# A change to a kernel

A Trainium2 kernel in Tile for eight cores. Each change is traced through the code before it is run; then its result is given, and at the end why.

## The inputs

From the reference program:

~~~python
kernel_name = 'mk_xattn_ffn_d1_seqx_r8_5b2e82'
~~~

The reference program's inputs, by name, type and shape, before any split over the cores:

~~~text
x: bfloat16 [16, 128, 128]
ctx_1024: bfloat16 [16, 128, 128]
L0_xattn_Wq: bfloat16 [128, 128]
L0_xattn_bq: bfloat16 [128]
L0_xattn_Wk: bfloat16 [128, 128]
L0_xattn_bk: bfloat16 [128]
L0_xattn_Wv: bfloat16 [128, 128]
L0_xattn_bv: bfloat16 [128]
L0_xattn_Wo: bfloat16 [128, 128]
L0_xattn_bo: bfloat16 [128]
L0_ffn_w1: bfloat16 [4, 128, 512]
L0_ffn_b1: bfloat16 [4, 512]
L0_ffn_w2: bfloat16 [4, 512, 128]
L0_ffn_b2: bfloat16 [4, 128]
L0_ffn_wr: bfloat16 [128, 4]
L0_ffn_br: bfloat16 [4]
~~~

## The kernel

This version passes the check below.

~~~python
import numpy as np
import concourse.bass as bass
import concourse.tile as tile
from concourse import mybir
from concourse.libnrt import PhysicalAddress, get_dma_mask_from_physical, logical_to_physical_core_id
BF = mybir.dt.bfloat16
F32 = mybir.dt.float32
ALU = mybir.AluOpType
ACT = mybir.ActivationFunctionType
AX = mybir.AxisListType
ET = mybir.EngineType
R8 = float(1.0 / np.sqrt(8.0))
EPS = 1e-5
def _bf16_terms(x, n):
    r = []
    for _ in range(n):
        b = np.float32(np.sqrt(max(x, 0.0)))
        b = (b.view(np.uint32) & np.uint32(0xFFFF0000)).view(np.float32)
        r.append(float(b))
        x -= float(b) ** 2
    return r
EPS3 = _bf16_terms(128 * EPS, 3)
def input_shard_spec():
    sh = (("core_a", "core_b", "hbm"), None, None)
    return {"x": sh, "ctx_1024": sh}
def _bc(ap, axis, n):
    a = ap.unsqueeze(axis)
    shape = list(a.shape)
    shape[axis] = n
    return a.broadcast_to(shape)
def kernel(tc, ins, outs):
    nc = tc.nc
    out = outs[0]
    g = lambda n: ins[n]
    with (
        tc.sbuf_pool(name="sb", bufs=1) as sb,
        tc.psum_pool(name="ps", bufs=2) as ps,
    ):
        with tc.manual_schedule(engines={ET.Activation, ET.DVE, ET.PE, ET.SP, ET.Pool}):
            o_sb = body(tc, nc, g, sb, ps)
        got = nc.dram_tensor("gathered", [8, 2, 128, 128], BF, kind="Internal")
        mark = nc.dram_tensor("mark", [1, 1], BF, kind="Internal")
        halves = [got[:, b, :, :] for b in range(2)]
        res = out[:, :, :].rearrange("(r b) s d -> b r s d", b=2)
        with tc.collective(replica_groups=[list(range(8))], shared_outs=halves, sems=2) as cc:
            for arm in tc.SwitchCoreId([ET.Pool, ET.SP]):
                rank = arm.logical % 8
                root = [logical_to_physical_core_id(arm.logical - rank + r, arm.node_id_4, trn_type="TRN2") for r in range(8)]
                to = PhysicalAddress.from_phys(root[0], node_id=arm.node_id_4)
                mask = get_dma_mask_from_physical(int(arm) % 128, root[0])
                for b in range(2):
                    cc.remote_dma(got[rank, b, :, :], o_sb[b][:], remote_sem=cc.sems[b], pid=to.pnc, routing_id=to.rid, dma_engine_mask=mask)
                if rank == 0:
                    nc.sync.dma_start(out=mark[:, :], in_=o_sb[1][0:1, 0:1])
                    for b in range(2):
                        total = sum(get_dma_mask_from_physical(p, root[0]).bit_count() for p in root)
                        cc.wait_inc(cc.sems[b], total, acquire=[halves[b]])
                        nc.sync.dma_start(out=res[b], in_=halves[b])
def body(tc, nc, g, sb, ps):
    V, S, PE, GP = nc.vector, nc.scalar, nc.tensor, nc.gpsimd
    def T(shape, name, dt=BF):
        return sb.tile(shape, dt, name=name)
    def P(tag, name, dt=F32):
        return ps.tile([128, 512 if dt == F32 else 1024], dt, name=name, tag=tag)
    def mm(o, l, r, start=False, stop=True):
        PE.matmul(o, l, r, start=start, stop=stop, skip_group_check=True)
    x_sb, c_sb = T([128, 2, 128], "x_sb"), T([128, 2, 128], "c_sb")
    wq, wk, wv, wo = (T([128, 128], n) for n in ("wq", "wk", "wv", "wo"))
    w1, w2 = T([128, 4, 512], "w1"), T([128, 4, 4, 128], "w2")
    w1r, w1c = T([128, 4, 512], "w1r"), T([128, 4, 512], "w1c")
    wr, wrr, wrd = T([128, 4], "wr"), T([128, 4], "wrr"), T([128, 4], "wrd", F32)
    wrh, wrl = T([128, 4], "wrh"), T([128, 4], "wrl")
    bqk = T([128, 2], "bqk")
    bor, xb = T([128, 128], "bor"), T([128, 2, 128], "xb", F32)
    epr = T([128, 4], "epr")
    b1T = T([128, 4, 4], "b1T")
    b2p, bvp = T([128, 128], "b2p"), T([128, 128], "bvp")
    D = nc.sync.dma_start
    D(out=wq[:], in_=g("L0_xattn_Wq")[:, :])
    S.dma_start(out=c_sb[:], in_=g("ctx_1024")[:, :, :].rearrange("b s d -> s b d"))
    D(out=x_sb[:], in_=g("x")[:, :, :].rearrange("b s d -> s b d"))
    S.dma_start(out=wk[:], in_=g("L0_xattn_Wk")[:, :])
    D(out=bqk[:, 1:2], in_=g("L0_xattn_bk")[:].unsqueeze(1))
    D(out=bqk[:, 0:1], in_=g("L0_xattn_bq")[:].unsqueeze(1))
    S.preload_act_table_set("natural_log_exp_and_others")
    sh = T([128, 160], "sh")
    ident = sh[:, 15:143]
    blk = T([128, 16], "blk")
    msk = T([128, 16, 32], "msk")
    kte, kto = T([128, 2, 144], "kte"), T([128, 2, 144], "kto")
    row0p = T([128, 144], "row0p")
    row0 = row0p[:, 15:143]
    cTp = T([128, 2, 144], "cTp")
    cT = cTp[:, :, 15:143]
    gb, gbp = T([128, 4, 4], "gb"), T([128, 16, 4], "gbp")
    nmk = T([128, 4, 4, 4], "nmk")
    one, cen = T([128, 4], "one"), T([128, 128], "cen")
    lg = T([128, 2, 8], "lg", F32)
    mhalf, eps, ve = T([128, 1], "mhalf", F32), T([128, 1], "eps", F32), T([128, 2], "ve", F32)
    zz = T([128, 128], "zz")
    xT2 = T([128, 2, 128], "xT2")
    V.memset(zz[:], 0.0)
    V.memset(sh[:], 0.0)
    V.memset(blk[:], 1.0)
    V.memset(msk[:], 0.0)
    V.memset(eps[:], EPS)
    V.memset(kte[:], 0.0)
    V.memset(kto[:], 0.0)
    V.memset(bvp[:], 0.0)
    V.memset(row0p[:], 0.0)
    V.memset(row0p[0:1, 15:143], 1.0)
    V.memset(cTp[:], 0.0)
    V.memset(xT2[:], 1.0)
    GP.affine_select(out=sh[:], in_=sh[:], pattern=[[-1, 160]], compare_op=ALU.not_equal, fill=1.0, base=15, channel_multiplier=1)
    GP.affine_select(out=blk[:], in_=blk[:], pattern=[[-8, 16]], compare_op=ALU.is_ge, fill=0.0, base=0, channel_multiplier=1)
    GP.affine_select(out=blk[:], in_=blk[:], pattern=[[8, 16]], compare_op=ALU.is_ge, fill=0.0, base=7, channel_multiplier=-1)
    GP.affine_select(out=msk[:], in_=msk[:], pattern=[[-1, 16], [0, 32]], compare_op=ALU.is_ge, fill=-1.0e30, base=0, channel_multiplier=1)
    GP.memset(one[:], 1.0)
    GP.memset(nmk[:], 1.0)
    GP.affine_select(out=nmk[:], in_=nmk[:], pattern=[[1, 4], [0, 4], [-1, 4]], compare_op=ALU.not_equal, fill=0.0, base=0, channel_multiplier=0)
    GP.tensor_scalar(out=cen[:], in0=ident, scalar1=-1.0 / 128, scalar2=None, op0=ALU.add)
    blkq = T([128, 16], "blkq")
    GP.tensor_scalar(out=blkq[:], in0=blk[:], scalar1=bqk[:, 0:1], scalar2=R8, op0=ALU.mult, op1=ALU.mult)
    GP.memset(mhalf[:], -0.5)
    GP.memset(wrl[:], 0.0)
    GP.memset(lg[:], -1.0e30)
    GP.memset(b2p[:], 0.0)
    GP.memset(epr[:], 0.0)
    for i, e in enumerate(EPS3):
        GP.memset(epr[0:1, i:i + 1], e)
    D(out=wv[:], in_=g("L0_xattn_Wv")[:, :])
    D(out=bvp[0:1, :], in_=g("L0_xattn_bv")[:].unsqueeze(0))
    w1d = g("L0_ffn_w1")[:, :, :].rearrange("e d h -> d e h")
    w1rd = g("L0_ffn_w1")[:, 127, :].unsqueeze(0).broadcast_to([128, 4, 512])
    D(out=wo[:], in_=g("L0_xattn_Wo")[:, :])
    D(out=bor[:], in_=g("L0_xattn_bo")[:].unsqueeze(0).broadcast_to([128, 128]))
    D(out=w1[:, 0:2, :], in_=w1d[:, 0:2, :])
    D(out=w1r[:, 0:2, :], in_=w1rd[:, 0:2, :])
    D(out=w1[:, 2:4, :], in_=w1d[:, 2:4, :])
    D(out=w1r[:, 2:4, :], in_=w1rd[:, 2:4, :])
    with nc.allow_non_contiguous_dma("2048 biases"):
        D(out=b1T[:], in_=g("L0_ffn_b1")[:, :].rearrange("e (p j) -> p e j", j=4))
    D(out=w1c[127:128, :, :], in_=g("L0_ffn_b1")[:, :].unsqueeze(0))
    D(out=w2[:], in_=g("L0_ffn_w2")[:, :, :].rearrange("e (h j) d -> h e j d", j=4))
    D(out=wr[:], in_=g("L0_ffn_wr")[:, :])
    D(out=wrr[:], in_=g("L0_ffn_wr")[127, :].unsqueeze(0).broadcast_to([128, 4]))
    D(out=wrh[127:128, :], in_=g("L0_ffn_br")[:].unsqueeze(0))
    D(out=b2p[0:4, :], in_=g("L0_ffn_b2")[:, :])
    ws = T([128, 1], "ws", F32)
    wqc = T([128, 128], "wqc")
    V.tensor_reduce(out=ws[:], in_=wq[:], axis=AX.X, op=ALU.add)
    V.scalar_tensor_tensor(out=wqc[:], in0=ws[:].broadcast_to([128, 128]), scalar=-1.0 / 128, in1=wq[:], op0=ALU.mult, op1=ALU.add)
    xT = T([128, 2, 128], "xT")
    wkT, wvT, wqT = (T([128, 128], n) for n in ("wkT", "wvT", "wqT"))
    woTb = T([128, 257], "woTb")
    woT = woTb[:, 0:256].rearrange("p (c d) -> p c d", c=2)
    boc = woTb[:, 256:257]
    st1 = T([128, 2, 6], "st1", F32)
    mv1 = T([128, 2, 2], "mv1", F32)
    ln1 = T([128, 2], "ln1", F32)
    std1, rst1 = T([128, 2], "std1", F32), T([128, 2], "rst1", F32)
    dmy = P("o", "dmy")
    def warm(n, t):
        for _ in range(n):
            mm(t[:, 384:512], zz[:], zz[:], start=True)
    warm(23, dmy)
    cT_p = P("tr", "cT_p", BF)
    for b in range(2):
        PE.transpose(cT_p[:, b * 128:(b + 1) * 128], c_sb[:, b, :], ident)
    V.tensor_copy(cT, cT_p[:, 0:256].rearrange("p (b s) -> p b s", b=2))
    wq_p = P("tr", "wq_p", BF)
    PE.transpose(wq_p[:, 0:128], wqc[:], ident)
    S.copy(wqT[:], wq_p[:, 0:128])
    xT_p = P("o", "xT_p", BF)
    for b in range(2):
        PE.transpose(xT_p[:, b * 128:(b + 1) * 128], x_sb[:, b, :], ident)
    V.tensor_copy(xT[:].rearrange("p b s -> p (b s)"), xT_p[:, 0:256])
    wk_p = P("o", "wk_p", BF)
    PE.transpose(wk_p[:, 0:128], wk[:], ident)
    S.copy(wkT[:], wk_p[:, 0:128])
    for b in range(2):
        V.bn_stats(out=st1[:, b, :], in_=x_sb[:, b, :])
    q_p, k_p = [P("s", "q_p0"), P("s", "q_p1")], [P("h", "k_p0e"), P("h", "k_p0o"), P("o", "k_p1")]
    qT = T([128, 2, 128], "qT")
    warm(3, q_p[0])
    mm(q_p[0][:, 0:128], wqT[:], xT[:, 0, :], start=True)
    for i in range(2):
        mm(k_p[i][:, 0:128], wkT[:], cTp[:, 0, 15:143], start=True)
    mm(k_p[2][:, 0:128], wkT[:], cTp[:, 1, 15:143], start=True)
    mm(q_p[1][:, 0:128], wqT[:], xT[:, 1, :], start=True)
    V.tensor_scalar(out=kte[:, 0, 15:143], in0=k_p[0][:, 0:128], scalar1=bqk[:, 1:2], scalar2=None, op0=ALU.add)
    for b in range(2):
        V.bn_aggr(out=mv1[:, b, :], in_=st1[:, b, :])
    S.mul(qT[:, 0, :], q_p[0][:, 0:128], R8)
    S.activation(kte[:, 1, 15:143], k_p[2][:, 0:128], ACT.Identity, bias=bqk[:, 1:2])
    S.activation(kto[:, 0, 14:142], k_p[1][:, 0:128], ACT.Identity, bias=bqk[:, 1:2])
    pr = [T([128, 16, 128], f"pr{b}") for b in range(2)]
    sc = [None, None]
    def qk_mul(b, r, u0, n, eng=V):
        base = (kte, kto)[r][:, b, 2 * u0:2 * u0 + 128]
        src = bass.AP(tensor=base.tensor, offset=base.offset, ap=[base.ap[0], [2, n], [1, 128]])
        o = pr[b][:].rearrange("p (u r) s -> p r u s", r=2)[:, r, u0:u0 + n, :]
        eng.tensor_tensor(out=o, in0=_bc(qT[:, b, :], 1, n), in1=src, op=ALU.mult)
    def qk_mm(b, r, u0, n):
        if sc[b] is None:
            sc[b] = P("s", f"sc{b}")
        for u in range(u0, u0 + n):
            w = 2 * u + r
            mm(sc[b][:, w * 16:w * 16 + 16], pr[b][:, w, :], blk[:], start=(w == 0), stop=False)
    dg = T([128, 2, 128], "dg")
    kb = T([128, 32], "kb")
    kbw = T([128, 2, 256], "kbw")
    v = T([128, 2, 128], "v")
    cbo = T([128, 1], "cbo", F32)
    def w1_sub(eng, e, lo=0, hi=512):
        eng.tensor_tensor(out=w1c[0:127, e, lo:hi], in0=w1[0:127, e, lo:hi], in1=w1r[0:127, e, lo:hi], op=ALU.subtract)
    def wr_sub():
        GP.tensor_tensor(out=wrd[0:127, :], in0=wr[0:127, :], in1=wrr[0:127, :], op=ALU.subtract)
        GP.tensor_copy(wrh[0:127, :], wrd[0:127, :])
        GP.tensor_tensor(out=wrl[0:127, :], in0=wrd[0:127, :], in1=wrh[0:127, :], op=ALU.subtract)
    qk_mul(0, 0, 0, 8)
    qk_mul(0, 1, 0, 4)
    kb_p = P("tr", "kb_p")
    kbw_p = P("o", "kbw_p")
    def kbw_ev(b):
        S.copy(kbw[:, b, :].rearrange("p (w h) -> p w h", h=16), kbw_p[:].rearrange("p (w b h) -> p b w h", b=2, h=16)[:, b])
    vs = [T([128, 4, 128], f"vs{b}") for b in range(2)]
    vs_p = [None, None]
    bv_dh = bvp[:].rearrange("o (h d) -> o d h", d=8)
    def vs_bias(b, tag, w0, w1_):
        if vs_p[b] is None:
            vs_p[b] = P(tag, f"vs_p{b}")
        for w in range(w0, w1_):
            mm(vs_p[b][:, w * 128:(w + 1) * 128], row0p[:, w:w + 128], bv_dh, start=(w == 0), stop=False)
    def vs_mm(b):
        for w in range(4):
            mm(vs_p[b][:, w * 128:(w + 1) * 128], cTp[:, b, w:w + 128], wvT[:])
    def vs_ev(b):
        S.copy(vs[b][:].rearrange("p w c -> p (w c)"), vs_p[b][:])
    def fill(n, t):
        for _ in range(n):
            mm(t[:, 384:512], zz[:], zz[:])
    mm(kbw_p[:], ident, msk[:].rearrange("p w c -> p (w c)"), start=True, stop=False)
    mm(kb_p[:, 0:16], kte[:, 0, 15:143], blkq[:], start=True, stop=False)
    mm(kb_p[:, 16:32], kte[:, 1, 15:143], blkq[:])
    S.activation(ln1[:], mv1[:, :, 1], ACT.Ln, bias=eps[:])
    S.copy(kb[:], kb_p[:, 0:32])
    S.activation(std1[:], ln1[:], ACT.Exp, scale=0.5)
    wv_p = P("h", "wv_p", BF)
    PE.transpose(wv_p[:, 0:128], wv[:], ident)
    for w in range(16):
        mm(kbw_p[:, w * 32:(w + 1) * 32], sh[:, w:w + 128], kb[:], stop=(w == 15))
    S.mul(qT[:, 1, :], q_p[1][:, 0:128], R8)
    S.activation(kto[:, 1, 14:142], k_p[2][:, 0:128], ACT.Identity, bias=bqk[:, 1:2])
    V.tensor_scalar(out=dg[:, 0, :], in0=ident, scalar1=std1[:, 0:1], scalar2=None, op0=ALU.mult)
    qk_mul(0, 1, 4, 4)
    S.copy(wvT[:].rearrange("p (d h) -> p h d", d=8), wv_p[:, 0:128].rearrange("p (h d) -> p h d", d=8))
    wop = T([128, 128], "wop")
    GP.tensor_copy(wop[:].rearrange("o (d h) -> o d h", d=8), wo[:].rearrange("o (h d) -> o d h", d=8))
    GP.tensor_tensor(out=xb[:], in0=x_sb[:], in1=_bc(bor[:], 1, 2), op=ALU.add)
    qk_mul(1, 1, 4, 4, GP)
    w1_sub(GP, 0)
    kbw_ev(0)
    qk_mul(1, 0, 0, 8)
    qk_mm(0, 0, 0, 8)
    S.activation(rst1[:], ln1[:], ACT.Exp, scale=-0.5)
    qk_mm(0, 1, 0, 4)
    qk_mm(0, 1, 4, 4)
    mm(sc[0][:, 0:256], dg[:, 0, :], kbw[:, 0, :], stop=False)
    wo_p = P("o", "wo_p")
    mm(wo_p[:, 0:128], wop[:], ident, start=True)
    mm(wo_p[:, 128:256], wop[:], cen[:])
    mm(wo_p[:, 256:257], bor[:], ident[:, 0:1])
    vs_bias(0, "h", 0, 1)
    kbw_ev(1)
    S.copy(woTb[:], wo_p[:, 0:257])
    vs_bias(0, "h", 1, 4)
    vs_mm(0)
    qk_mm(1, 0, 0, 8)
    nm = T([128, 2, 16], "nm")
    a = [T([128, 16, 16], f"a{b}") for b in range(2)]
    ash = [T([128, 16, 16], f"ash{b}") for b in range(2)]
    def maxes(b):
        V.tensor_reduce(out=nm[:, b, :], in_=sc[b][:, 0:256].rearrange("p (w h) -> p h w", w=16), axis=AX.X, op=ALU.max, negate=True)
        mm(sc[b][:, 0:256], ident, _bc(nm[:, b, :], 1, 16))
        S.activation(a[b][:].rearrange("p w h -> p (w h)"), sc[b][:, 0:256], ACT.Exp, scale=rst1[:, b:b + 1])
    def shifts(b, w0, n):
        ap_ = P("tr", f"ash_p{b}{w0}")
        for k in range(n):
            w = w0 + k
            mm(ap_[:, k * 16:k * 16 + 16], sh[:, 30 - w:158 - w], a[b][:, w, :], start=(k == 0), stop=(k == n - 1))
        S.copy(ash[b][:, w0:w0 + n, :].rearrange("p w h -> p (w h)"), ap_[:, 0:n * 16])
    sm_p = [None]
    def sums(b):
        if sm_p[0] is None:
            sm_p[0] = P("h", "sm_p")
        for w in range(16):
            mm(sm_p[0][:, b * 16:(b + 1) * 16], ident, a[b][:, w, :], start=(w == 0), stop=(w == 15))
    maxes(0)
    pv = [T([128, 16, 128], f"pv{b}") for b in range(2)]
    o_p = [None, None]
    def av(b, w0, n):
        V.tensor_tensor(
            out=pv[b][:, w0:w0 + n, :].rearrange("p w (d h) -> p w d h", h=16),
            in0=_bc(v[:, b, :].rearrange("p (d h) -> p d h", h=16), 1, n) if w0 else vs[b][:, 0:n, :].rearrange("p w (d h) -> p w d h", h=16),
            in1=_bc((ash if w0 else a)[b][:, w0:w0 + n, :], 2, 8), op=ALU.mult)
    def av_mm(b, w0, n):
        if o_p[b] is None:
            o_p[b] = P("o", f"o_p{b}")
        for w in range(w0, w0 + n):
            mm(o_p[b][:, 0:128], pv[b][:, w, :], sh[:, w:w + 128] if w0 else ident, start=(w == 0), stop=(w == 15))
    v_p = P("o", "v_p")
    for b in range(2):
        mm(v_p[:, b * 128:(b + 1) * 128], row0, bv_dh, start=(b == 0), stop=False)
    for b in range(2):
        mm(v_p[:, b * 128:(b + 1) * 128], cTp[:, b, 15:143], wvT[:])
    mm(v_p[:, 256:257], cen[:], boc)
    vs_ev(0)
    qk_mul(1, 1, 0, 4)
    V.tensor_scalar(out=dg[:, 1, :], in0=ident, scalar1=std1[:, 1:2], scalar2=None, op0=ALU.mult)
    V.tensor_copy(v[:].rearrange("p b c -> p (b c)"), v_p[:, 0:256])
    qk_mm(1, 1, 0, 8)
    mm(sc[1][:, 0:256], dg[:, 1, :], kbw[:, 1, :], stop=False)
    w1_sub(GP, 1)
    vs_bias(1, "h", 0, 4)
    shifts(0, 4, 4)
    shifts(0, 8, 8)
    S.copy(cbo[:], v_p[:, 256:257])
    maxes(1)
    av(0, 0, 4)
    vs_mm(1)
    sums(0)
    av_mm(0, 0, 4)
    sm, rc = T([128, 2, 16], "sm", F32), T([128, 2, 128], "rc")
    rT = T([128, 2, 128], "rT", F32)
    oT = T([128, 2, 128], "oT")
    x2_p, x2T_p = [None, None], [None, None]
    sq, rst2 = T([128, 131], "sq"), T([128, 2], "rst2")
    x2, x2T = T([128, 2, 128], "x2", F32), T([128, 2, 128], "x2T", F32)
    def ln_act(b):
        S.activation(sm[:, b, :], sm_p[0][:, b * 16:(b + 1) * 16], ACT.Ln)
    def recip_act(b):
        S.activation(rc[:, b, :].rearrange("p (d h) -> p d h", h=16), _bc(sm[:, b, :], 1, 8), ACT.Exp, scale=-1.0)
    s_gp = [None, None]
    def sums_gp(b):
        src, n = a[b], 8
        while n:
            d = T([128, n, 16], f"sum{b}{n}", F32)
            GP.tensor_tensor(out=d[:], in0=src[:, 0:n, :], in1=src[:, n:2 * n, :], op=ALU.add)
            src, n = d, n // 2
        s_gp[b] = src
    def recip(b):
        V.reciprocal(sm[:, b, :], s_gp[b][:, 0, :])
    def rc_bc(b):
        GP.tensor_copy(rc[:, b, :].rearrange("p (d h) -> p d h", h=16), _bc(sm[:, b, :], 1, 8))
    def r_tr(b, ev):
        t = P("tr", f"rT_p{b}")
        mm(t[:, 0:128], rc[:, b, :], ident, start=True)
        ev(rT[:, b, :], t[:, 0:128])
    def norm(b):
        V.tensor_tensor(out=oT[:, b, :], in0=o_p[b][:, 0:128], in1=rT[:, b, :], op=ALU.mult)
    def x2c_seed(b):
        t = x2_p[b] = P("s", f"x2_p{b}")
        mm(t[:, 0:128], xT[:, b, :], cen[:], start=True, stop=False)
        mm(t[:, 0:128], boc.broadcast_to([128, 128]), cen[:], stop=False)
        mm(t[:, 128:131], row0, epr[:, 0:3], stop=False)
    def x2T_seed(b):
        t = x2T_p[b] = P("tr", f"x2T_p{b}")
        mm(t[:, 0:128], cen[:], xT[:, b, :], start=True, stop=False)
    def x2c_mm(b):
        mm(x2_p[b][:, 0:128], oT[:, b, :], woT[:, 1, :])
        mm(x2T_p[b][:, 0:128], woT[:, 1, :], oT[:, b, :])
    def ln2_stats(b):
        S.activation(sq[:], x2_p[b][:, 0:131], ACT.Square, scale=float(1.0 / np.sqrt(128.0)), accum_out=ve[:, b:b + 1])
        GP.tensor_tensor(out=rst2[:, b:b + 1], in0=ve[:, b:b + 1], in1=mhalf[:], op=ALU.pow)
    def x2T_ev(b):
        if b == 0:
            S.activation(x2T[:, b, :], x2T_p[b][:, 0:128], ACT.Identity, bias=cbo[:])
        else:
            V.tensor_scalar(out=x2T[:, b, :], in0=x2T_p[b][:, 0:128], scalar1=cbo[:], scalar2=None, op0=ALU.add)
    rb_p = [None, None]
    def x2_mm(b, tag):
        t = rb_p[b] = P(tag, f"rb_p{b}")
        mm(t[:, 128:256], oT[:, b, :], woT[:, 0, :], start=True, stop=False)
    def ln2_norm(b):
        mm(rb_p[b][:, 0:128], rst2[:, b:b + 1].broadcast_to([128, 128]), ident, stop=False)
        V.tensor_tensor(out=xT2[0:127, b, :], in0=rb_p[b][0:127, 0:128], in1=x2T[0:127, b, :], op=ALU.mult)
    def x2_add(b):
        V.tensor_tensor(out=x2[:, b, :], in0=rb_p[b][:, 128:256], in1=xb[:, b, :], op=ALU.add)
    RT = T([128, 4], "RT")
    top, hs = T([128, 2, 8], "top", F32), T([128, 2], "hs", F32)
    hm = T([128, 2, 4], "hm", F32)
    th, gt = T([128, 2, 4], "th", F32), T([128, 2, 4], "gt", F32)
    def router_mm(b, t):
        l_p = t[:, 256 + 4 * b:260 + 4 * b]
        mm(l_p, xT2[:, b, :], wrh[:], stop=False)
        mm(l_p, xT2[:, b, :], wrl[:])
        return l_p
    def router_max(b):
        V.max(out=top[:, b, :], in_=lg[:, b, :])
    def router(b):
        V.tensor_scalar(out=hs[:, b:b + 1], in0=top[:, b, 0:1], scalar1=top[:, b, 1:2], scalar2=-0.5, op0=ALU.add, op1=ALU.mult)
        V.tensor_scalar(out=hm[:, b, :], in0=lg[:, b, 0:4], scalar1=top[:, b, 1:2], scalar2=0.5, op0=ALU.is_ge, op1=ALU.mult)
    def gates(b):
        S.activation(th[:, b, :], lg[:, b, 0:4], ACT.Tanh, bias=hs[:, b:b + 1])
    def gates_mul(b):
        V.scalar_tensor_tensor(out=gt[:, b, :], in0=th[:, b, :], scalar=1.0, in1=hm[:, b, :], op0=ALU.add, op1=ALU.mult)
    yv = {}
    hT = [[T([128, 512], f"hT{b}{e}") for e in range(4)] for b in range(2)]
    acc = T([128, 2, 128], "acc", F32)
    o_sb = [T([128, 128], f"o_sb{b}") for b in range(2)]
    w1j = w1c[:].rearrange("d e (p j) -> d e j p", j=4)
    h_ps = {}
    def gelu(b, e):
        S.activation(hT[b][e][:], h_ps[b, e][:], ACT.Gelu)
    def hw1(b, e, tag, act=True):
        h_p = h_ps[b, e] = P(tag, f"h{b}{e}")
        for j in range(4):
            mm(h_p[:, j * 128:(j + 1) * 128], w1j[:, e, j, :], xT2[:, b, :], start=(j == 0), stop=(j == 3))
        if act:
            gelu(b, e)
    def yseed(b, es, tag):
        t = P(tag, f"y_p{b}{es[0]}")
        for k, e in enumerate(es):
            yv[b, e] = t[:, k * 128:(k + 1) * 128]
            mm(yv[b, e], RT[:, e:e + 1].broadcast_to([128, 128]), ident, start=(k == 0), stop=False)
    def yw2(b, e):
        for j in range(4):
            mm(yv[b, e], hT[b][e][:, j * 128:(j + 1) * 128], w2[:, e, j, :], stop=(j == 3))
    def combine(b, e):
        V.scalar_tensor_tensor(
            out=o_sb[b][:] if e == 3 else acc[:, b, :], in0=yv[b, e], scalar=gt[:, b, e:e + 1],
            in1=x2[:, b, :] if e == 0 else acc[:, b, :], op0=ALU.mult, op1=ALU.add)
    ln_act(0)
    vs_ev(1)
    sums_gp(1)
    av(0, 4, 4)
    av(0, 8, 4)
    av(0, 12, 4)
    av(1, 0, 4)
    shifts(1, 4, 4)
    recip_act(0)
    shifts(1, 8, 8)
    av_mm(0, 4, 4)
    S.preload_act_table(ACT.Gelu)
    av_mm(0, 8, 4)
    av(1, 4, 4)
    r_tr(0, V.tensor_copy)
    av_mm(0, 12, 4)
    av(1, 8, 4)
    norm(0)
    recip(1)
    rc_bc(1)
    av(1, 12, 4)
    w1_sub(V, 3)
    x2c_seed(0)
    x2T_seed(0)
    av_mm(1, 0, 4)
    av_mm(1, 4, 4)
    x2c_mm(0)
    av_mm(1, 8, 4)
    ln2_stats(0)
    S.activation(gb[:], b1T[:], ACT.Gelu)
    r_tr(1, S.copy)
    x2T_ev(0)
    x2_mm(0, "h")
    x2c_seed(1)
    av_mm(1, 12, 4)
    V.tensor_tensor(out=gbp[:], in0=_bc(gb[:].rearrange("p e j -> p (e j)"), 2, 4), in1=nmk[:].rearrange("p e j f -> p (e j) f"), op=ALU.mult)
    w1_sub(V, 2)
    c_p = P("o", "c_p")
    def c_mm(k0, k1):
        for k in range(k0, k1):
            mm(c_p[:, 0:4], w2[:, k // 4, k % 4, :], gbp[:, k, :], stop=(k == 15))
    norm(1)
    mm(c_p[:, 0:4], b2p[:], one[:], start=True, stop=False)
    c_mm(0, 3)
    ln2_norm(0)
    wr_sub()
    c_mm(3, 16)
    x2T_seed(1)
    x2c_mm(1)
    x2T_ev(1)
    V.tensor_copy(RT[:], c_p[:, 0:4])
    x2_add(0)
    ln2_stats(1)
    hw1(0, 0, "h")
    x2_mm(1, "tr")
    l0 = router_mm(0, rb_p[1])
    V.tensor_copy(lg[:, 0, 0:4], l0)
    hw1(0, 1, "s")
    router_max(0)
    router(0)
    yseed(0, (0,), "o")
    yseed(0, (1,), "o")
    yseed(0, (2,), "tr")
    hw1(0, 2, "h", False)
    gates(0)
    gelu(0, 2)
    ln2_norm(1)
    hw1(0, 3, "s")
    yw2(0, 0)
    gates_mul(0)
    l1 = router_mm(1, rb_p[1])
    V.tensor_copy(lg[:, 1, 0:4], l1)
    router_max(1)
    combine(0, 0)
    router(1)
    hw1(1, 0, "h")
    gates(1)
    yw2(0, 1)
    combine(0, 1)
    x2_add(1)
    hw1(1, 2, "s", False)
    hw1(1, 1, "h")
    gelu(1, 2)
    yw2(0, 2)
    gates_mul(1)
    combine(0, 2)
    yseed(1, (0,), "o")
    yseed(1, (2,), "s")
    yseed(1, (1,), "o")
    yw2(1, 0)
    combine(1, 0)
    hw1(1, 3, "h")
    yw2(1, 1)
    combine(1, 1)
    yseed(0, (3,), "tr")
    yw2(0, 3)
    combine(0, 3)
    yseed(1, (3,), "tr")
    yw2(1, 2)
    combine(1, 2)
    yw2(1, 3)
    combine(1, 3)
    return o_sb
~~~

## The check

Each version is built for the chip and then run in the instruction-level simulator with its race detector on. The run must end, and the outputs must be finite and agree with the reference within bounds. A version can fail by a data race, a semaphore race, a deadlock, NaN or inf, wrong values, a read of memory that it has not written, or a refusal by the build. The simulator fills memory that was never written with NaN and refuses most reads of bytes that still belong to an earlier tile. Tile gives a tile its slot at its first write; tiles of one tag take their slots in the order in which the code first writes them, while other ready work may be reordered; a deadlock over slots is found when the kernel is built.

## Change 1, to the kernel above

~~~diff
--- before.py
+++ after.py
@@ -224,7 +224,7 @@
     kbw_p = P("o", "kbw_p")
     def kbw_ev(b):
         S.copy(kbw[:, b, :].rearrange("p (w h) -> p w h", h=16), kbw_p[:].rearrange("p (w b h) -> p b w h", b=2, h=16)[:, b])
-    vs = [T([128, 4, 128], f"vs{b}") for b in range(2)]
+    vs = [T([128, 4, 128], "vs0")]
     vs_p = [None, None]
     bv_dh = bvp[:].rearrange("o (h d) -> o d h", d=8)
     def vs_bias(b, tag, w0, w1_):
@@ -302,13 +302,13 @@
     def av(b, w0, n):
         V.tensor_tensor(
             out=pv[b][:, w0:w0 + n, :].rearrange("p w (d h) -> p w d h", h=16),
-            in0=_bc(v[:, b, :].rearrange("p (d h) -> p d h", h=16), 1, n) if w0 else vs[b][:, 0:n, :].rearrange("p w (d h) -> p w d h", h=16),
-            in1=_bc((ash if w0 else a)[b][:, w0:w0 + n, :], 2, 8), op=ALU.mult)
+            in0=_bc(v[:, b, :].rearrange("p (d h) -> p d h", h=16), 1, n) if w0 or b else vs[b][:, 0:n, :].rearrange("p w (d h) -> p w d h", h=16),
+            in1=_bc((ash if w0 or b else a)[b][:, w0:w0 + n, :], 2, 8), op=ALU.mult)
     def av_mm(b, w0, n):
         if o_p[b] is None:
             o_p[b] = P("o", f"o_p{b}")
         for w in range(w0, w0 + n):
-            mm(o_p[b][:, 0:128], pv[b][:, w, :], sh[:, w:w + 128] if w0 else ident, start=(w == 0), stop=(w == 15))
+            mm(o_p[b][:, 0:128], pv[b][:, w, :], sh[:, w:w + 128] if w0 or b else ident, start=(w == 0), stop=(w == 15))
     v_p = P("o", "v_p")
     for b in range(2):
         mm(v_p[:, b * 128:(b + 1) * 128], row0, bv_dh, start=(b == 0), stop=False)
@@ -322,13 +322,11 @@
     qk_mm(1, 1, 0, 8)
     mm(sc[1][:, 0:256], dg[:, 1, :], kbw[:, 1, :], stop=False)
     w1_sub(GP, 1)
-    vs_bias(1, "h", 0, 4)
     shifts(0, 4, 4)
     shifts(0, 8, 8)
     S.copy(cbo[:], v_p[:, 256:257])
     maxes(1)
     av(0, 0, 4)
-    vs_mm(1)
     sums(0)
     av_mm(0, 0, 4)
     sm, rc = T([128, 2, 16], "sm", F32), T([128, 2, 128], "rc")
@@ -432,23 +430,23 @@
             out=o_sb[b][:] if e == 3 else acc[:, b, :], in0=yv[b, e], scalar=gt[:, b, e:e + 1],
             in1=x2[:, b, :] if e == 0 else acc[:, b, :], op0=ALU.mult, op1=ALU.add)
     ln_act(0)
-    vs_ev(1)
     sums_gp(1)
+    w1_sub(GP, 2, 0, 256)
     av(0, 4, 4)
     av(0, 8, 4)
     av(0, 12, 4)
+    recip_act(0)
+    shifts(1, 0, 8)
+    shifts(1, 8, 8)
     av(1, 0, 4)
-    shifts(1, 4, 4)
-    recip_act(0)
-    shifts(1, 8, 8)
+    r_tr(0, S.copy)
+    S.preload_act_table(ACT.Gelu)
     av_mm(0, 4, 4)
-    S.preload_act_table(ACT.Gelu)
+    av(1, 4, 4)
     av_mm(0, 8, 4)
-    av(1, 4, 4)
-    r_tr(0, V.tensor_copy)
     av_mm(0, 12, 4)
+    norm(0)
     av(1, 8, 4)
-    norm(0)
     recip(1)
     rc_bc(1)
     av(1, 12, 4)
@@ -467,7 +465,6 @@
     x2c_seed(1)
     av_mm(1, 12, 4)
     V.tensor_tensor(out=gbp[:], in0=_bc(gb[:].rearrange("p e j -> p (e j)"), 2, 4), in1=nmk[:].rearrange("p e j f -> p (e j) f"), op=ALU.mult)
-    w1_sub(V, 2)
     c_p = P("o", "c_p")
     def c_mm(k0, k1):
         for k in range(k0, k1):
@@ -480,6 +477,7 @@
     c_mm(3, 16)
     x2T_seed(1)
     x2c_mm(1)
+    w1_sub(V, 2, 256, 512)
     x2T_ev(1)
     V.tensor_copy(RT[:], c_p[:, 0:4])
     x2_add(0)
~~~

### Trace

1. The hunks in order.
 - `vs` shrinks to the single tile `vs0`.
 - `av` and `av_mm` switch on `w0 or b`: batch 1 with w0=0 now reads `v` and `ash[1]` and multiplies by `sh[:, w:w + 128]`.
 - `vs_bias(1, "h", 0, 4)` and `vs_mm(1)` go, so tag "h" loses `vs_p1`.
 - The middle sequence loses `vs_ev(1)` and gains `w1_sub(GP, 2, 0, 256)`. `recip_act(0)` moves up. `shifts(1, 0, 8)` replaces `shifts(1, 4, 4)`. `av(1, 0, 4)` comes after both shifts. `r_tr(0, S.copy)` moves ahead of `av_mm(0, 4, 4)`, as does the Gelu preload after it. `norm(0)` moves before `av(1, 8, 4)`.
 - `w1_sub(V, 2)` is dropped, and `w1_sub(V, 2, 256, 512)` appears after `x2c_mm(1)`.

2. Leftover indices of `vs`. Is `vs[1]` or `vs_p[1]` still reached? The remaining calls are `vs_bias(0, "h", 0, 1)`, `vs_bias(0, "h", 1, 4)`, `vs_mm(0)` and `vs_ev(0)`. In `av`, `vs[b]` sits in the else arm, which runs only for w0=0 and b=0. Index 1 is never evaluated.

3. Who writes `ash[1][:, 0:4, :]`? `shifts(1, 0, 8)` runs w = 0..7 and ends in `S.copy(ash[b][:, w0:w0 + n, :]...)`, filling 0:8. `shifts(1, 8, 8)` fills 8:16. Both stand in the code before `av(1, 0, 4)`, which reads 0:4, and before `av(1, 4, 4)`, which reads 4:8. Tile therefore records the read after the write. `v[:, 1, :]` is written by `V.tensor_copy(v[:]...)` much earlier. `ash[0][:, 0:4]` is never written, but batch 0 at w0=0 picks `a`, so it is never read.

4. Arithmetic of the new batch 1 path. `sh[p, j]` is 1 where j = p + 15. The shift lhsT is `sh[:, 30 - w:158 - w]`: at w=0 the columns are 30:158, within 160; at w=7 they are 23:151. Output row m takes p = m + 15 - w, so `ash[m] = a[m + 15 - w]`, with zero where p exceeds 127. The product with `v[m]` then meets `sh[:, w:w + 128]`, which sends row m to column n = m + 15 - w. Query n thus gets a[n]·v[n + w - 15]: at w=0 key n-15, at w=3 key n-12, at w=15 key n.

 The old path used `cTp[:, b, w:w + 128]`, whose row n is key n + w - 15, with zero for negative keys and the bias from `row0p[:, w:w + 128]` only where the key exists. In the new path `v` holds the bias in all 128 rows, and keys below 0 have no row m. The two agree up to bf16 rounding, which is what w = 4..15 already carries.

5. Accumulation bits. `av_mm(1, 0, 4)` still starts with w=0, `start=True`, over 128 columns, and w=15 comes last in code. In `shifts(1, 0, 8)`, k=0 has the start flag; later slices of 16 columns find their bits clear and overwrite, as the Trainium skill's PSUM page states for a matmul without `first_mm`. The 8·16 = 128 columns fit one bank, and all are written before the copy reads `0:128`.

6. Tag "tr" order and slots. The sequence is `cT_p, wq_p, kb_p, ash_p04, ash_p08, ash_p10, ash_p18, rT_p0, x2T_p0, rT_p1, x2T_p1, rb_p1`. With two slots, `ash_p10` needs `ash_p04` copied, `rT_p0` needs `ash_p10` copied, and `x2T_p0` needs `ash_p18` copied. ACT order there is `ln_act(0)`, `recip_act(0)`, copy of ash 0:8, copy of ash 8:16, copy of rT, preload. PE order is `sums(0)`, `av_mm(0, 0, 4)`, two shifts, `r_tr(0)`, `av_mm(0, 4, 4)`. Each ACT step waits only for an earlier PE or ACT step: `ln_act(0)` on `sums(0)`, `recip_act(0)` on `ln_act(0)`, each copy of ash on its shift, the copy of rT on `r_tr(0)`. `r_tr(0)` on PE waits for `rc[0]` from `recip_act(0)`, which precedes the copies. No circle forms.

7. DVE against PE. DVE order is av(0,4), av(0,8), av(0,12), av(1,0), av(1,4), `norm(0)`, av(1,8), `recip(1)`, av(1,12). `norm(0)` waits for `av_mm(0, 12, 4)` and `rT`. That matmul needs `pv[0]` 12:16, made by an earlier DVE instruction, and `rT` comes from ACT. av(1,0) waits for ACT copies whose matmuls stand before `r_tr(0)` and need only `a[1]`. Could PE be blocked by something DVE has not issued? `av_mm(1, 0, 4)` follows `x2c_seed(0)`, and neither precedes what `norm(0)` needs. The order closes.

8. Tag "h" without `vs_p1` begins `k_p0e, k_p0o, wv_p, vs_p0, sm_p, rb_p0, h00, h02`. `sm_p` needs `wv_p` released, by the `wvT` copy. `rb_p0` needs `vs_p0` released, by `vs_ev(0)`. `h00` needs `sm_p` released, by `ln_act(0)`. All those readers stand earlier in ACT order. From `rb_p0` on, the two-behind neighbours match the old ones. Tags "o" and "s" keep their order.

9. Table state. The preload of Gelu now follows the rT copy; `recip_act(0)` (Exp) and `ln_act(0)` (Ln) both precede it, and batch 1's reciprocal is `V.reciprocal`. The ScalarE page of the Trainium skill puts cheap functions such as copy in every set. No Exp or Ln is left behind the preload.

10. `w1c[0:127, 2]`. Columns 0:256 come from GpSimd after `sums_gp(1)`, and 256:512 from VectorE before `x2T_ev(1)`. They are disjoint, and partition 127 comes by DMA. The first reader, `hw1(0, 2, "h", False)`, stands after both, so all 512 columns are ordered before its strided reads. GpSimd touches only SBUF, and its wait is on the w1 DMA alone, so `rc_bc(1)` is only delayed. The new ACT evacuation of `rT_p0` reads PSUM and writes fp32 SBUF, which is legal.

11. SBUF falls by one `vs` tile. The riskiest new access is `av(1, 0, 4)` reading `ash[1][:, 0:4, :]`; `shifts(1, 0, 8)` above it closes that, and the matching `sh[:, w:w + 128]` in `av_mm` keeps the values. No fault was found on any schedule; the forecast is a pass.

Verdict before the run: it passes the check (chance of passing: 93 in 100).

### Result

The version passed the check.

## Why change 1 passed

A near version read memory that it had not written, or went out of bounds:

~~~text
concourse.bass_interp.WorkerFailure: Worker process crashed during simulation: 1 (exit code 1), 2 (exit code 1), 3 (exit code 1), 4 (exit code 1), 5 (exit code 1), 6 (exit code 1), 7 (exit code 1), 8 (exit code 1)
Worker 1 raised RuntimeError: Attempt to read data for sbuf tensor ash1_367 (id: 73) accessed memory that's uninitialized
(The other workers' errors are in this exception's `raised`, and on stderr.)
~~~

From that version to this one:

~~~diff
--- before.py
+++ after.py
@@ -436,8 +436,8 @@
     av(0, 8, 4)
     av(0, 12, 4)
-    av(1, 0, 4)
     recip_act(0)
     shifts(1, 0, 8)
     shifts(1, 8, 8)
+    av(1, 0, 4)
     r_tr(0, S.copy)
     S.preload_act_table(ACT.Gelu)
~~~

Batch 1 now takes windows 0 to 3 from `ash[1][:, 0:4, :]`, because `av` selects `(ash if w0 or b else a)[b]`. The only writer of those bytes is the `S.copy` inside `shifts(1, 0, 8)`; `shifts(1, 8, 8)` fills 8 to 15.

The place most easily broken is the position of `av(1, 0, 4)`. It stands after both shifts, so the copy is traced before the multiply and Tile makes the multiply wait for it.

The near version had `av(1, 0, 4)` directly after `av(0, 12, 4)`, ahead of `shifts(1, 0, 8)`. No write of windows 0 to 3 was then traced before the read, so there was nothing to wait for, and the run stopped with `sbuf tensor ash1_367` and "accessed memory that's uninitialized". The message names the tile but not the instruction; `av(1, 0, 4)` is the reader, since no other read of `ash[1]` stands ahead of `shifts(1, 0, 8)` and the move of that line is the whole difference. Before the change the early place was sound, because `av(1, 0, 4)` read `a[1]` and `vs[1]`.

The rule comes from the code and the message: Tile orders a read only after writes that the code puts before it. The values stay right because `av_mm` now multiplies batch 1's first four windows by `sh[:, w:w + 128]`, undoing the shift of `30 - w:158 - w`.

On a chip. No chip run of this version is shown, and a pass in the simulator leaves that open.

The trace in hindsight. The forecast was right. Step 3 decided it: it named the writer of `ash[1]` windows 0 to 3 and placed it before `av(1, 0, 4)`; step 4 closed the values, and its columns 30:158 and 23:151 recount correctly.

The slot pairings and the ACT and PE orders of step 6 recount correctly; its "tr" sequence only stops early, at `rb_p1`, and leaves out `y_p02`, `y_p03` and `y_p13`, whose order the change does not touch.

Step 8 is false where it says "From `rb_p0` on, the two-behind neighbours match the old ones": with `vs_p1` in the list, `rb_p0` stood two behind `vs_p1`, and now it stands two behind `vs_p0`, as the same step says. The neighbours match only from `h00` on. Nothing broke, because `vs_ev(0)` releases `vs_p0` well before `x2_mm(0, "h")`.

Step 10 is false where it says that the GpSimd wait "is on the w1 DMA alone": `w1_sub` also reads `w1r`, which a separate DMA fills. That DMA is issued early and waits for nothing in this part of the code, so the conclusion stands.

The pass settles the slot doubts of steps 6 to 8 for the build.

To carry over. When an operand is switched to another tile, find the line that writes that slice and check that the code puts it before the moved or unmoved reader; Tile orders only what is traced earlier.
